# A change to a kernel

A Trainium2 kernel in raw Bass. Each change is traced through the code before it is run; then its result is given, and at the end why.

## The inputs

From the reference program:

~~~python
kernel_name = 'mk_gnn_ffn_d4_gnn_r16_9f5d5f'
~~~

The reference program's inputs, by name, type and shape:

~~~text
x: float32 [625, 768]
src: int32 [10000]
dst: int32 [10000]
edge_type_3: int32 [10000]
node_type_3: int32 [625]
L0_gnn_t: float32 []
L0_gnn_W1: float32 [768, 1536]
L0_gnn_b1: float32 [1536]
L0_gnn_bn_gamma: float32 [1536]
L0_gnn_bn_beta: float32 [1536]
L0_gnn_bn_mean: float32 [1536]
L0_gnn_bn_var: float32 [1536]
L0_gnn_W2: float32 [1536, 768]
L0_gnn_b2: float32 [768]
L0_ffn_gate_w: float32 [8, 768]
L0_ffn_w1: float32 [8, 768, 192]
L0_ffn_b1: float32 [8, 192]
L0_ffn_w2: float32 [8, 192, 768]
L0_ffn_b2: float32 [8, 768]
L1_gnn_W1: float32 [768, 768]
L1_gnn_b1: float32 [768]
L1_gnn_W2: float32 [768, 768]
L1_gnn_b2: float32 [768]
L1_ffn_router_w: float32 [8, 768]
L1_ffn_w1: float32 [8, 128, 768]
L1_ffn_w2: float32 [8, 768, 128]
L2_gnn_W1: float32 [1024, 768]
L2_gnn_att_src1: float32 [8, 128]
L2_gnn_att_dst1: float32 [8, 128]
L2_gnn_b1: float32 [1024]
L2_gnn_W2: float32 [768, 1024]
L2_gnn_att_src2: float32 [1, 768]
L2_gnn_att_dst2: float32 [1, 768]
L2_gnn_b2: float32 [768]
L2_ffn_slot_params: float32 [768, 8, 4]
L2_ffn_scale: float32 []
L2_ffn_W_down: float32 [8, 768, 96]
L2_ffn_b_down: float32 [8, 96]
L2_ffn_W_up: float32 [8, 96, 768]
L2_ffn_b_up: float32 [8, 768]
L3_gnn_node_emb: float32 [3, 128]
L3_gnn_w_rel1: float32 [3, 896, 896]
L3_gnn_w_root1: float32 [896, 896]
L3_gnn_b1: float32 [896]
L3_gnn_w_rel2: float32 [3, 896, 768]
L3_gnn_w_root2: float32 [896, 768]
L3_gnn_b2: float32 [768]
L3_gnn_w_rel3: float32 [3, 768, 768]
L3_gnn_w_root3: float32 [768, 768]
L3_gnn_b3: float32 [768]
L3_ffn_gate_w: float32 [8, 768]
L3_ffn_w1: float32 [8, 768, 192]
L3_ffn_b1: float32 [8, 192]
L3_ffn_w2: float32 [8, 192, 768]
L3_ffn_b2: float32 [8, 768]
~~~

## The kernel

This version passes the check below. Parts that the changes do not touch are left out, as marked.

~~~python
import numpy as np
import concourse.bass as bass
import concourse.mybir as mybir
from concourse.alu_op_type import AluOpType as ALU
from contextlib import ExitStack
f32, f32r = mybir.dt.float32, mybir.dt.float32r
bf16, i16, i32, u32 = mybir.dt.bfloat16, mybir.dt.int16, mybir.dt.int32, mybir.dt.uint32
ACT = mybir.ActivationFunctionType
AX = mybir.AxisListType
P = 128
NODES, D = 625, 768
NT, TN = 5, 125
NP = NODES + 1
CH = [(0, 314), (314, 312)]
KD = D // P
# ... lines 16 to 46 left out
HEADS, HEAD_DIM = 8, 128
# ... lines 48 to 50 left out
RING = 3
TURN_LAG = 2
LOW_LAG = 3
# ... lines 54 to 62 stand in the diff
CONSTS = 25
UP_UNITS = dict(g0=12, f0=12, f1=8, f3=12)
DOWN = {
    "g0d": (12, 384, 2, 2), "f0d": (12, 384, 2, 2), "g1a": (6, 384, 2, 2), "g1b": (6, 384, 2, 2),
    "f1d": (8, 384, 2, 2), "g2a": (6, 256, 4, 3), "g2b": (8, 384, 2, 2),
# ... lines 68 to 70 left out
def down_units(key):
    k, _, chunks, per = DOWN[key]
# ... lines 73 to 79 left out
FIRST_UNIT, at = {}, 0
for kind, key in SEQ_A + SEQ_B + SEQ_C:
    FIRST_UNIT[kind, key] = at
# ... lines 83 to 86 left out
COLS, at = {}, 0
# ... lines 88 to 91 left out
    at += n
NCOLS = at
def job_of(s, j):
# ... lines 95 to 107 stand in the diff
        user[b] = sem, value
        groups.append((label, idx))
        closing.append((label, idx))
    def give_back(label, n):
        spare.extend(where[label, i][0] for i in n)
    def turned_behind(label, sem, following, first=0, between=None):
        several(label, NT, sem, first)
# ... lines 115 to 117 left out
        for n in range(NT):
            add(label, NT + n, sem, first + NT + n + 1)
# ... lines 120 to 127 left out
    def several(label, n, sem, first=0, per=1):
        for i in range(n):
            add(label, i, sem, first + (i + 1) * per)
    def several_from(label, first, n, sem):
        for i in range(first, first + n):
            add(label, i, sem, i + 1)
    def sweep(label, before_last=()):
# ... lines 135 to 139 left out
    def ffn(f, tiles):
# ... lines 141 to 152 left out
                add(f + "_cB", j - lag, f + "_weighted", j - lag + 1)
        if f == "f1":
# ... lines 155 to 160 stand in the diff
    sweep("A", (("g0_maxT", 0, "g0_max_read", 1), ("g0_maxB", 0, "g0_maxB_read", 1)))
    for j in range(2 * KD):
# ... lines 163 to 172 left out
    several("g2_foldT", 1, "g2_fold_read")
    several("g1a", 2 * NT, "g1a_read")
# ... lines 175 to 192 stand in the diff
        if h < HEADS:
            several_from("g2p_agg", 2 * h, 2, "g2p_mean")
        if h == 0:
            pairs("g2p_uvT", 2)
        if h:
            several_from("g2p_outT", 2 * (h - 1), 2, "g2p_relu")
# ... lines 199 to 211 stand in the diff
            pairs("g2q_uvB", 0, 4)
        closing.extend(ends)
        give_back("g2b", range(c * NT, (c + 1) * NT))
# ... lines 215 to 242 left out
def families():
# ... lines 244 to 246 left out
        for layer, total in totals:
# ... lines 248 to 254 left out
    for kind in ("aggregated", "centre"):
        family(kind, each("f0 g1 f1 g2 f3", NT))
    for half in ("high", "low"):
        family("T_" + half, each("f0_x f1_x g2_x f2_x g3a_h g3b_h g3c_h f3_x", 2 * NT))
        for layer in "f0_x f1_x g2_x f2_x g3a_h g3b_h g3c_h f3_x".split():
# ... lines 260 to 264 left out
    for layer in "g0_x f0_x f1_x g2_x f2_x g3a_h g3b_h g3c_h f3_x".split():
# ... lines 266 to 269 left out
    for kind, n in (("routed", 1), ("routerT_read", 2), ("shifted", 1), ("exp", 1), ("probs", 1), ("combine", 4),
                    ("cT_pad", 1), ("combineT", NT), ("cpad_clear", 1)):
# ... lines 272 to 287 left out
    family("acc", each("g3a g3b g3c", 2 * NT * FEEDS))
    for kind, a, r in (("hot", 2 * ET, 2 * ET), ("hot_used", ET - SPANS, ET - SPANS), ("rounded", SPANS * NT, R_DRAINS),
# ... lines 290 to 296 stand in the diff
    for kind, n in (("rows_high", 2), ("rows_low", 2), ("colT_read", 2), ("fifth", 1)):
        family(kind, each("g2p g2q", n))
    return table
FAMILY = families()
def network(nc, x_in, edges_in, wa, wb, wc, cols_in, bias_in, rows_in, att_in, scalars_in, w_down_in,
            w_up_in, emb_in, types_in, w1_in, w2_in, heads_in, out):
    ctx = ExitStack()
    with ctx:
        sems = {}
        def S(event):
            name = FAMILY.get(event, (event, 0))[0]
            if name not in sems:
                sems[name] = ctx.enter_context(nc.semaphore(name))
            return sems[name]
        def E(event, count):
            return S(event), count + FAMILY.get(event, (event, 0))[1]
# ... lines 313 to 316 left out
        def up32(n):
            return -(-n // 32) * 32
# ... lines 319 to 324 left out
        def at_(name, shape, dt, off):
            return nc.alloc_sbuf_tensor_at(name, shape, dt, offset=off)
# ... lines 327 to 329 left out
        XT = region(2 * up32(K1 * NP * 4) + 64)
        HT = region(2 * 12 * NP * 4)
        NM = region(2 * NT * D1 * 4)
        xt_lo_off = XT + up32(K1 * NP * 4)
# ... lines 334 to 350 left out
        src_hot = at_("src_hot", [P, OSLOTS, NODES], bf16, XT)
        dst_hot = at_("dst_hot", [P, OSLOTS, CH[0][1]], bf16, XT + up32(OSLOTS * NODES * 2))
        msg = at_("msg", [TN, NT, D], f32, xt_lo_off)
        xT_full = at_("xT_full", [P, KD, NP], f32, xt_lo_off)
# ... lines 355 to 362 stand in the diff
        prob_early = [at_(f"prob_early{i}", [TN, NT, NP], f32, (ht_lo_off, HT)[i] + 7488) for i in range(2)]
        uB_early = [at_(f"uB_early{i}", [TN, 2, NP], f32, (ht_lo_off, HT)[i]) for i in range(2)]
        def prob_of(layer, h):
            return prob_early[h] if layer == "g2p" and h < 2 else prob[h % 2]
        def uB_of(layer, h):
            return uB_early[h] if layer == "g2p" and h < 2 else uB[h % 2]
# ... lines 369 to 386 left out
        TSLOTS = 6
        tmp_off = region(TSLOTS * CH[0][1] * 4)
# ... lines 389 to 428 left out
        a_cols, a_src5, a_max = sm(NT * 16), sm(NT * 8), sm(NT * 8)
# ... lines 430 to 433 left out
        emb = at_("emb", [RELS, TYPE_DIM], f32, tmp_off + 3200)
        rows_K = at_("rows_K", [P, NP], f32r, gat_small)
        uvT = [at_(f"uvT{i}", [40, NP], f32r, gat_small + (i + 1) * up32(NP * 4)) for i in range(2)]
        assert gat_small + 3 * up32(NP * 4) <= NM + 2 * NT * D1 * 4
        sel = at_("sel", [P, HEADS, P], f32r, ht_lo_off + 8 * NP * 4)
        uv = [at_(f"uv{i}", [TN, NT, 40], f32r, ht_lo_off + 8 * NP * 4 + 4096 + i * 800) for i in range(2)]
# ... lines 440 to 449 stand in the diff
        f2s = [NM]
        def f2_new(name, shape):
            off = f2s[0]
            f2s[0] += up32(int(np.prod(shape[1:])) * 4)
# ... lines 454 to 476 left out
        rounded = at_("rounded", [TN, NT, HALF], f32, tmp_off)
        assert NT * HALF * 4 <= TSLOTS * CH[0][1] * 4
        parts_off = XT + up32(OSLOTS * (NODES + 2 * HALF) * 2) + 704
        fraction_parts = at_("fraction_parts", [TN, NT, HALF], f32, up32(parts_off))
        assert up32(parts_off) + NT * HALF * 4 <= xt_lo_off
        fraction_sums = at_("fraction_sums", [TN, NT, HALF], f32, HT + 52224)
# ... lines 483 to 489 stand in the diff
        def r_view(buffer, d):
            s0, s1, wide = R_BANKS[d % R_RANKS]
# ... lines 492 to 500 left out
        def await_group(engine, label, i):
            engine.wait_ge(*E("group_closed", CLOSED[label, i] + 1))
# ... lines 503 to 517 left out
        def _(sp):
# ... lines 519 to 522 left out
            def load(first, src, width):
                def body(u, q, k):
                    sp.wait_ge(*E("unit_split", u - RING + 1))
# ... lines 526 to 531 left out
            sp.wait_ge(*E("g2_h2", 2 * NT))
# ... lines 533 to 547 left out
        def _(pool):
# ... lines 549 to 561 left out
            made = 5
            for q in range(4):
                rows = slice(32 * q, 32 * q + 4)
                for kind, a, b, first in ((0, 0, P, True), (1, 0, 64, True), (1, 64, P, False), (2, 0, P, False)):
                    pool.wait_ge(*E("consts", made))
# ... lines 567 to 572 left out
                pool.wait_ge(*E("consts", made))
# ... lines 574 to 576 left out
            pool.wait_ge(*E("consts", made))
            def split(width, before=0):
                def body(u, q, k):
                    pool.wait_ge(*E(f"raw_full{k}", 16 * q + 16))
                    if not (isinstance(u, int) and u < RING):
                        pool.wait_ge(*E("unit_used", u - RING + 1))
# ... lines 583 to 585 left out
                    pool.tensor_tensor(w_lo[:, k, 0:width], raw[:, k, 0:width], f(w_hi[:, k, 0:width]),
                                       ALU.subtract).then_inc(S("unit_split"), 1)
# ... lines 588 to 591 left out
            for u in range(RING, 2 * RING):
                split(UNIT)(u, u // RING, u % RING)
            pool.wait_ge(*E("g0_bias_full", 16))
            for n in range(NT):
                pool.wait_ge(*E("g0_doubled", n + 1))
                pool.tensor_tensor(x[0:TN, n], x[0:TN, n], bias[0:TN, 0:D], ALU.add).then_inc(S("g0_residual"), 1)
            shared = FIRST_UNIT["d", "g2a"] + ROUNDED_AT[4][0]
            n_shared = sum(len(units) for units in ROUNDED_AT.values())
            after = shared + n_shared
            ring_units(pool, 2 * RING, shared - 2 * RING, split(UNIT))
            for i, u in enumerate(range(shared, after)):
                k = u % RING
                pool.wait_ge(*E(f"raw_full{k}", 16 * (u // RING) + 16))
                pool.wait_ge(*E("unit_used", u - RING + 1))
                pool.wait_ge(*E("unit_rounded", i + 1))
                pool.tensor_tensor(w_lo[:, k, 0:UNIT], raw[:, k, 0:UNIT], f(w_hi[:, k, 0:UNIT]),
                                   ALU.subtract).then_inc(S("unit_split"), 1)
# ... lines 609 to 612 left out
        def _(act):
# ... lines 614 to 623 left out
            def tile_high(label, k, n):
                for i, (a, b) in ((2 * n, (0, 4)), (2 * n + 1, (4, k))):
                    await_group(act, label, i)
                    act.activation(xT_hi[:, a:b, n * TN:(n + 1) * TN],
                                   bank(label, i)[:, 0:(b - a) * TN].rearrange("p (k n) -> p k n", n=TN),
                                   ACT.Copy).then_inc(S(label + "_high"), 1)
# ... lines 630 to 632 left out
            def normal_rows(s):
                for n in range(NT + TURN_LAG):
                    if n < NT:
# ... lines 636 to 641 left out
                        if s == "g1":
                            act.wait_ge(*E("g1_xn", n + 1))
                            act.activation(nm_hi[:, n, 0:D], xn_g1[:, n], ACT.Copy).then_inc(S("g1_nodes_high"), 1)
                    if n >= TURN_LAG and s != "g1":
                        tile_high(s + "_xT", KD, n - TURN_LAG)
            def nodes_high(full, width, src, high, before=0):
                for n in range(NT):
                    act.wait_ge(*E(full, before + n + 1))
                    act.activation(nm_hi[:, n, 0:width], src[:, n, 0:width], ACT.Copy).then_inc(S(high), 1)
# ... lines 651 to 726 left out
            def product_high(n):
                act.wait_ge(*E("g0_num_full", n + 1))
                act.activation(nm_hi[:, n, 0:D], msg[:, n], ACT.Copy).then_inc(S("g0_num_high"), 1)
            for n in range(NT):
# ... lines 731 to 735 left out
                act.activation(e_hi[:, n], e_full[n % 2][:], ACT.Copy).then_inc(S("g0_exp_high"), 1)
# ... lines 737 to 743 left out
            act.activation(gates[:, :, 0], cols[:, COLS["f0_gate"][0]:COLS["f3_gate"][1]].rearrange(
                "p (k e) -> p k e", e=EXPERTS), ACT.Copy).then_inc(S("gates_high"), 1)
            def turned_rows():
                act.wait_ge(*E("g0_num_low", NT))
                for i in range(2 * NT):
                    n, (a, b) = i // 2, ((0, 4), (4, KD))[i % 2]
                    await_group(act, "g0_xT", i)
                    act.activation(xT_full[:, a:b, n * TN:(n + 1) * TN],
                                   bank("g0_xT", i)[:, 0:(b - a) * TN].rearrange("p (k n) -> p k n", n=TN),
                                   ACT.Copy).then_inc(S("g0_xT_copied"), 1)
# ... lines 754 to 796 left out
            act.activation(folded_1[:, :, 0:16], bank("g2_foldT", 0)[:, 0:16 * KD].rearrange("p (k c) -> p k c", c=16),
                           ACT.Copy).then_inc(S("g2_fold_high"), 1)
# ... lines 799 to 807 left out
            def rows_high(layer, c):
                c0, cn = CH[c]
# ... lines 810 to 822 stand in the diff
                    act.activation(uvT[half][:, a * TN:b * TN], bank(layer + "_uvT", i)[0:40, 0:(b - a) * TN], ACT.Copy
                                   ).then_inc(S(layer + "_uvT_read"), 1)
            def shifts(layer, h):
                for i in range(4):
                    c0, cn = CH[i % 2]
                    await_group(act, layer + "_uvB", 4 * h + i)
                    act.activation(uB_of(layer, h)[:, i // 2, c0:c0 + cn], bank(layer + "_uvB", 4 * h + i)[0:TN, 0:cn],
                                   ACT.Copy).then_inc(S(layer + "_uvB_read"), 1)
            def powers(layer, h, s):
                made = NT * h + s
                if s == 0:
                    act.wait_ge(*E(layer + "_uvB_read", 4 * h + 4))
                    act.wait_ge(*E(layer + "_fifth", 1))
                    if h >= 4:
                        await_group(act, "g2p_agg", 2 * (h - 2) + 1)
                if made >= 3:
                    act.wait_ge(*E(layer + "_greater", made - 2))
                act.activation(prob_of(layer, h)[:, s], uB_of(layer, h)[:, 0], ACT.Exp, bias=a_cols[0:TN, 16 * s + h:16 * s + h + 1])
                act.activation(lesser[:, made % 3], uB_of(layer, h)[:, 1], ACT.Exp,
                               bias=a_src5[0:TN, 8 * s + h:8 * s + h + 1]).then_inc(S(layer + "_powers"), 1)
            for i in range(4 * NT):
                n, c = i % NT, i // NT
                await_group(act, "g2a", i)
                act.activation(h1[:, n, 2 * c:2 * c + 2, 0:HEAD_DIM],
                               bank("g2a", i)[0:TN, 0:256].rearrange("p (h d) -> p h d", h=2), ACT.Copy
# ... lines 848 to 861 stand in the diff
                    act.wait_ge(*E("unit_used", u - RING + 1))
                    act.activation(w_hi[:, u % RING, 0:UNIT], raw[:, u % RING, 0:UNIT], ACT.Copy
                                   ).then_inc(S("unit_rounded"), 1)
            def head_out(h):
                for i, (a, b) in enumerate(((0, 4), (4, NT))):
                    await_group(act, "g2p_outT", 2 * h + i)
                    if h:
                        act.wait_ge(*E("g2p_low", h))
                    act.activation(head_T[:, a * TN:b * TN], bank("g2p_outT", 2 * h + i)[:, 0:(b - a) * TN],
# ... lines 871 to 883 stand in the diff
                for n in range(NT):
                    await_group(act, "g2b", c * NT + n)
                    act.activation(h2[:, n, 2 + c * 384:2 + (c + 1) * 384], bank("g2b", c * NT + n)[0:TN, 0:384], ACT.Copy
# ... lines 887 to 893 stand in the diff
            for s in range(NT):
                powers("g2q", 0, s)
# ... lines 896 to 911 left out
            act.dma_start(node_type_i[:], types_in.to_broadcast([RELS, NODES])).then_inc(S("types_loaded"), 16)
# ... lines 913 to 977 left out
        def _(dve):
# ... lines 979 to 983 left out
            TT, TS, STT = dve.tensor_tensor, dve.tensor_scalar, dve.scalar_tensor_tensor
# ... lines 985 to 1043 left out
            def clear_pad(name):
                dve.memset(f(xT_hi[:, :, NODES:NP]), 0.0).then_inc(S(name), 1)
                dve.memset(f(xT_lo[:, :, NODES:NP]), 0.0).then_inc(S(name), 1)
# ... lines 1047 to 1059 left out
            def split_destinations():
                link(TS(dst_adds[:], edge[:, 1], float(HALF), None, ALU.is_ge))
                TS(dst_place[:], dst_adds[:], -float(HALF), None, ALU.mult).then_inc(S("dst_split"), 1)
                dve.wait_ge(*E("dst_split", 1))
                TT(dst_place[:], dst_place[:], edge[:, 1], ALU.add).then_inc(S("dst_split"), 1)
                TS(dst_adds[:], dst_adds[:], FRACTION - 1.0, 1.0, ALU.mult, ALU.add).then_inc(S("dst_split"), 1)
# ... lines 1066 to 1069 left out
            def one_hots(label, source, target, during):
                def hot(label, source, t, k):
                    TS(src_hot[0:TN, k], iota[:, 0:NODES], source[:, t:t + 1], None, ALU.is_equal
                       ).then_inc(S(label + "_hot"), 1)
                    TS(dst_hot[0:TN, k], iota[:, 0:HALF + 1], dst_place[:, t:t + 1], dst_adds[:, t:t + 1],
                       ALU.is_equal, ALU.mult).then_inc(S(label + "_hot"), 1)
# ... lines 1076 to 1097 left out
                for span, (first, tiles) in enumerate(zip(SPAN_FIRST, SPAN_TILES)):
                    for t in range(OSLOTS):
                        if span:
                            if t < OSLOTS - 1:
                                dve.wait_ge(*E(label + "_hot_used", first - span + 1 - OSLOTS + t + 1))
# ... lines 1103 to 1108 left out
                    for q in range(1, tiles // OSLOTS):
                        for k in range(OSLOTS):
                            dve.wait_ge(*E(label + "_hot_used", first - span + (q - 1) * OSLOTS + k + 1))
# ... lines 1112 to 1173 left out
            def route(s):
# ... lines 1175 to 1228 left out
                if s != "f1":
                    dve.wait_ge(*E(s + "_rows_split", 1))
                    TS(bias8_signed[:], f(bias8_parts[:]), sign, None, ALU.mult).then_inc(S(s + "_rows_split"), 1)
# ... lines 1232 to 1234 left out
            def clear_before(s, event, count):
                dve.wait_ge(*E(event, count))
                dve.memset(cpad[:], 0.0).then_inc(S(s + "_cpad_clear"), 1)
                dve.memset(f(cT[:, NODES:NP]), 0.0).then_inc(S(s + "_cT_pad"), 1)
                clear_pad(s + "_xT_pad")
            def attention_begin():
                dve.memset(f(sel[:]), 0.0).then_inc(S("sel"), 1)
                dve.wait_ge(*E("sel", 1))
                for q in range(4):
                    at = slice(32 * q, 32 * q + 8)
                    dve.tensor_copy(sel[at], ident[at, at].unsqueeze(2).to_broadcast([8, HEADS, P])).then_inc(S("sel"), 1)
                for half in range(2):
                    dve.memset(f(uv[half][:, :, 8:32]), 0.0).then_inc(S("uv_pads"), 1)
                    dve.memset(f(uvT[half][:, NODES:NP]), 0.0).then_inc(S("uv_pads"), 1)
                dve.memset(f(folded_2[:]), 0.0).then_inc(S("second_folded"), 1)
                dve.wait_ge(*E("second_folded", 2 * HEADS + 1))
# ... lines 1251 to 1253 left out
                dve.wait_ge(*E("g2_masked", 2 * NT))
                dve.tensor_reduce(no_edge[0:TN], maskT[:], AX.X, ALU.max).then_inc(S("no_edge"), 1)
# ... lines 1256 to 1285 left out
            def messages(span, q):
                if (span, q) == (0, 3):
# ... lines 1288 to 1298 left out
                    TS(bn_s, col("bn_var"), 1e-5, None, ALU.add).then_inc(S("bn_var"), 1)
# ... lines 1300 to 1340 left out
            dve.memset(f(xT_hi[:, :, NODES:NP]), 0.0).then_inc(S("g0_xT_pad"), 1)
            dve.wait_ge(*E("g0_num_low", NT))
            dve.memset(xT_full[:, :, NODES:NP], 0.0).then_inc(S("g0_xT_pad"), 1)
# ... lines 1344 to 1390 left out
            def fold_second(kind):
                dve.wait_ge(*E("w2_loaded", 32))
                for k in range(HEADS):
                    made = kind * HEADS + k
                    if made >= 2:
                        dve.wait_ge(*E("second_folded", made - 1))
# ... lines 1397 to 1418 left out
            messages_low("g1b", "g1b_agg", KD)
            await_group(dve, "g1b_agg", 2 * KD - 1)
# ... lines 1421 to 1448 stand in the diff
                    TT(rows_K[64:P, c0:c0 + cn], bank(layer + "_rows", c)[0:64, 0:cn], f(rows_K[0:64, c0:c0 + cn]),
                       ALU.subtract).then_inc(S(layer + "_rows_low"), 1)
            scores = a_cols[0:TN].rearrange("p (n t e) -> p n t e", t=2, e=8)
            def score_columns(layer):
                for i, (a, b) in enumerate(((0, 4), (4, NT))):
# ... lines 1454 to 1459 left out
                TS(v8(a_src5), scores[:, :, 0], 0.2, None, ALU.mult).then_inc(S(layer + "_fifth"), 1)
            def shift_parts(layer, half, heads):
# ... lines 1462 to 1464 left out
                dve.wait_ge(*E(layer + "_max_done", NT * heads))
                link(TT(most, most, no_edge[0:TN].unsqueeze(2).to_broadcast([TN, NT, 4]), ALU.subtract))
                link(TT(most, most, target, ALU.add))
                link(STT(leaky, most, 0.2, most, ALU.mult, ALU.max))
                TT(both[:, :, 0:4], target, leaky, ALU.subtract)
# ... lines 1470 to 1477 stand in the diff
                        dve.wait_ge(*E(layer + "_powers", made + 1))
                        STT(pr[:, s], pr[:, s], 3.0, lesser[:, made % 3], ALU.min, ALU.max
                            ).then_inc(S(layer + "_greater"), 1)
                    if s:
# ... lines 1482 to 1497 stand in the diff
                total = prob8[0:TN, NT * h:NT * h + NT]
                def sums(i):
# ... lines 1500 to 1502 left out
                for i, (a, b) in enumerate(parts):
                    await_group(dve, "g2p_agg", 2 * h + i)
                    TS(total[:, a:b], sums(i)[:, :, HEAD_DIM], 1e-16, None, ALU.add).then_inc(S("g2p_sum"), 1)
# ... lines 1506 to 1509 left out
                for i, (a, b) in enumerate(parts):
                    TT(mean[:, h % 2, a:b], sums(i)[:, :, 0:HEAD_DIM],
                       total[:, a:b].unsqueeze(2).to_broadcast([TN, b - a, HEAD_DIM]), ALU.mult
                       ).then_inc(S("g2p_mean"), 1)
            def head_low(h):
# ... lines 1515 to 1521 stand in the diff
                if h == 3:
                    for half in (hT_hi, hT_lo):
                        dve.memset(f(half[:, 0:HEADS, NODES:NP]), 0.0).then_inc(S("hT_pads"), 1)
                if h >= 3:
                    head_low(h - 3)
            rows_low("g2q")
# ... lines 1528 to 1533 left out
            await_group(dve, "g2p_agg", 2 * HEADS - 1)
# ... lines 1535 to 1573 left out
            for n in range(NT):
                TS(xn[:, n], xn[:, n], sum8[0:TN, n:n + 1], None, ALU.mult).then_inc(S("f2_unit"), 1)
# ... lines 1576 to 1602 left out
            TS(logitsT[:, 0:NODES], logitsT[:, 0:NODES], row_sum[:], None, ALU.mult).then_inc(S("f2_dispatchT"), 1)
# ... lines 1604 to 1613 left out
            def relation_hot(t):
# ... lines 1615 to 1621 left out
                TS(r_src[0:TN, k], iota[:, 0:NODES], edge[:, 0, t:t + 1], None, ALU.is_equal).then_inc(S("R_hot"), 1)
# ... lines 1623 to 1632 left out
            TS(type_hot[:], node_type_i[:], rel_index[0:RELS], None, ALU.is_equal).then_inc(S("type_hot"), 1)
# ... lines 1634 to 1762 left out
        def _(pe):
            def open_bank(label, i):
                b, user = WHERE[label, i]
                if user:
                    pe.wait_ge(*E(*user))
                return banks[b]
            closed = [0]
            def close(ins, label, i):
                assert CLOSED[label, i] == closed[0], (label, i)
                closed[0] += 1
                ins.then_inc(S("group_closed"), 1)
# ... lines 1774 to 1793 left out
            def up(s, j):
# ... lines 1795 to 1797 left out
                if c == 0:
                    pe.wait_ge(*E("unit_split", u + 1))
# ... lines 1800 to 1805 left out
                if c:
                    pe.drain().then_inc(S("unit_used"), 1)
            def down(key, label, lhs_hi, lhs_lo, ready, feed=0, seed=None, after=None, tile_ready=None, turn=None,
                     beside=None):
                kt, cw, chunks, per = DOWN[key]
                for c in range(chunks):
# ... lines 1812 to 1814 left out
                    for k, n in order:
                        u, pos = divmod(feed * kt * chunks + c * kt + k, per)
                        u += FIRST_UNIT["d", key]
                        w = slice(pos * cw, (pos + 1) * cw)
                        if pos == 0 and n == 0:
                            pe.wait_ge(*E("unit_split", u + 1))
# ... lines 1821 to 1834 left out
                        if pos == per - 1 and n == NT - 1:
                            if k == kt - 1:
                                last = pe.drain()
                            last.then_inc(S("unit_used"), 1)
# ... lines 1839 to 1847 left out
            def gather(label, k, counts_of, nodes, needed):
                for j in range(2 * k):
                    ft, (c0, cn) = j // 2, CH[j % 2]
                    dst = open_bank(label, j)
                    for half in (nm_hi, nm_lo):
                        for s in range(NT):
                            if needed(j, s):
                                pe.wait_ge(*E(nodes + ("_high" if half is nm_hi else "_low"), needed(j, s)))
# ... lines 1856 to 1893 left out
            def expert_layer(s, tiles, gate):
# ... lines 1895 to 1905 left out
                for j in range(jobs + EXPERT_LAG):
# ... lines 1907 to 1929 left out
                    if j >= EXPERT_LAG:
                        i = j - EXPERT_LAG
                        m, (c0, cn) = i // 2, CH[i % 2]
                        q, kind = (m // 3, m % 3) if tiles == 12 else (m // 2, 2 * (m % 2))
# ... lines 1934 to 2020 left out
            def score_rows(layer, c, folded, hi, lo, k):
                c0, cn = CH[c]
                dst = open_bank(layer + "_rows", c)
# ... lines 2024 to 2026 left out
                close(last, layer + "_rows", c)
            def source_broadcast(layer, h):
# ... lines 2029 to 2038 stand in the diff
                    for n in range(a, b):
                        last = pe.transpose(dst[0:TN, (n - a) * P:(n - a + 1) * P], f(rows_K[:, n * TN:(n + 1) * TN]),
                                            ident[:])
                    close(last, layer + "_colT", i)
            def shift_rows(layer, half):
                pe.wait_ge(*E(layer + "_uv", half + 1))
# ... lines 2045 to 2049 left out
            def shift_broadcast(layer, h):
                pe.wait_ge(*E(layer + "_uvT_read", 2 * (h // 4) + 2))
                for i in range(4):
                    c0, cn = CH[i % 2]
                    dst = open_bank(layer + "_uvB", 4 * h + i)
                    close(pe.matmul(dst[0:TN, 0:cn], sel[0:40, 4 * (i // 2) + h % 4, 0:TN], uvT[h // 4][:, c0:c0 + cn],
                                    start=True, stop=True), layer + "_uvB", 4 * h + i)
            pe.wait_ge(*E("g2_xT_pad", 2))
            pe.wait_ge(*E("fold_pads", 3))
            pe.wait_ge(*E("g2_fold_read", 1))
            pe.wait_ge(*E("sel", 5))
# ... lines 2061 to 2086 stand in the diff
                    for h in SOURCES_AT.get(i, ()):
                        source_broadcast("g2p", h)
                    if i == COLUMNS_AT:
                        score_columns("g2p")
                    if i == SHIFTS_AT:
# ... lines 2092 to 2122 left out
            def last_scores(c, k):
                if (c, k) == LAST_ROWS:
                    pe.wait_ge(*E("g2p_low", HEADS))
# ... lines 2126 to 2135 left out
            down("g2b", "g2b", hT_hi, hT_lo, lambda k: pe.wait_ge(*E("g2p_low", k + 1)), beside=last_scores)
            pe.wait_ge(*E("g2_h2", NT))
            pe.wait_ge(*E("h2_ones", 1))
            for i in range(2 * NT):
                n, c = i % NT, i // NT
                at = slice(386 * c, 386 + 384 * c)
                if i == NT:
                    pe.wait_ge(*E("g2_h2", 2 * NT))
# ... lines 2144 to 2236 left out
            for key, k, ready in (("g3a", K1, "g3_xn"), ("g3b", K1, "g3b_nodes"), ("g3c", KD, "g3c_nodes")):
# ... lines 2238 to 2248 left out
                for r in range(RELS):
# ... lines 2250 to 2253 left out
                    first = 2 * k * r
                    down(key, f"{key}_rel{r}", xT_hi, xT_lo,
                         lambda t: pe.wait_ge(*E(key + "_low", first + 2 * t + 2)), feed=r + 1,
# ... lines 2257 to 2264 left out
def down_slices(w, key):
    k, cw, chunks, per = DOWN[key]
# ... lines 2267 to 2269 left out
def laid_out(i):
# ... lines 2271 to 2301 left out
    def pairs(v):
        return v.reshape(4, 2, D)[:, [0, 0, 1, 1, 0, 1]].reshape(-1, D)
# ... lines 2304 to 2332 left out
~~~

## The check

Each version is built for the chip and then run in the instruction-level simulator with its race detector on. The run must end, and the outputs must be finite and agree with the reference within bounds. A version can fail by a data race, a semaphore race, a deadlock, NaN or inf, wrong values, a read of memory that it has not written, or a refusal by the build. The simulator fills memory that was never written with NaN and refuses most reads of bytes that still belong to an earlier tile.

## Change 1, to the kernel above

~~~diff
--- before.py
+++ after.py
@@ -54,9 +54,11 @@
 SMALL = 608
 EXPERT_LAG = 5
 ROWS_AT = {1: 0, 2: 1}
-SOURCES_AT = {3: (0, 1), 5: (2,), 7: (3,), 9: (4,), 11: (5,), 13: (6,), 16: (7,)}
-COLUMNS_AT, SHIFTS_AT, FIRST_SHIFT, NEXT_SHIFT = 4, 11, 13, 17
-ROUNDED_AT = {4: (3, 4), 9: (5, 6), 14: (7,)}
+SOURCES_AT = {3: (0, 1), 5: (2,), 7: (3,), 8: (4,), 10: (5,), 12: (6,), 14: (7,)}
+COLUMNS_AT, SHIFTS_AT, FIRST_SHIFT, NEXT_SHIFT = 4, 10, 11, 15
+ROUNDED_AT = {3: (3,), 4: (4,), 8: (5,), 9: (6,)}
+HALF_ROWS, LATER_ROWS = 314, 312
+SOURCE_BANKS = ((4, 5), (6, 7))
 LAST_ROWS, LAST_SOURCES, LAST_SHIFTS, LAST_SHIFT = (0, 4), (0, 6), (1, 1), (1, 3)
 LN_EPS = 1e-5
 FAR = -2.0 ** 100
@@ -95,13 +97,17 @@
     if s == "g0" and j < 6:
         return j % 3, j // 3
     return j // 2, j % 2
+def half_tiles(c):
+    first = [(0, 0), (0, 1), (1, 0), (1, 1)] if c == 0 else [(0, 0), (1, 0), (0, 1), (1, 1)]
+    return first + [(2, 0), (2, 1), (3, 0), (4, 0), (3, 1), (4, 1)]
 def plan_groups():
     groups = []
     where = {}
     closing = []
     spare, user = list(range(8)), {}
-    def add(label, idx, sem, value, held=False):
-        b = spare.pop(0)
+    def add(label, idx, sem, value, held=False, b=None):
+        b = spare[0] if b is None else b
+        spare.remove(b)
         if not held:
             spare.append(b)
         where[label, idx] = b, user.get(b)
@@ -155,6 +161,9 @@
             turned_behind("f1_down", "f1_x", "g2")
         else:
             several(f + "_down", 2 * NT, f + "_x")
+    def sources(layer, h, at):
+        for c in range(2):
+            add(layer + "_asB", 2 * h + c, layer + "_max_done", NT * (h + 1), b=at[c])
     def pairs(label, first=0, n=2):
         for i in range(first, first + n):
             add(label, i, label + "_read", i + 1)
@@ -175,18 +184,29 @@
     several("g1b_agg", 2 * KD, "g1b_low")
     turned_behind("g1b", "g1_x", "f1", between=lambda: several("g2_maskT", 2 * NT, "g2_masked"))
     ffn("f1", 8)
-    for i in range(4 * NT):
-        add("g2a", i, "g2_h1", i + 1)
-        if i in ROWS_AT:
-            add("g2p_rows", ROWS_AT[i], "g2p_rows_low", ROWS_AT[i] + 1)
-        for h in SOURCES_AT.get(i, ()):
-            pairs("g2p_asB", 2 * h)
-        if i == COLUMNS_AT:
-            pairs("g2p_colT")
-        if i == SHIFTS_AT:
-            pairs("g2p_uvT")
-        if i in (FIRST_SHIFT, NEXT_SHIFT):
-            pairs("g2p_uvB", 0 if i == FIRST_SHIFT else 4, 4)
+    for c in range(4):
+        for n, half in half_tiles(c):
+            i = c * NT + n
+            if half == 0:
+                add("g2a", i, "g2_h1", i + 1)
+                closing.pop()
+                continue
+            closing.append(("g2a", i))
+            if i in ROWS_AT:
+                add("g2p_rows", ROWS_AT[i], "g2p_rows_low", ROWS_AT[i] + 1)
+            if i == min(SOURCES_AT):
+                spare = [b for b in spare if b not in (4, 5, 6, 7)]
+            for h in SOURCES_AT.get(i, ()):
+                spare.extend(SOURCE_BANKS[h % 2])
+                sources("g2p", h, SOURCE_BANKS[h % 2])
+                spare = [b for b in spare if b not in (4, 5, 6, 7)]
+            if i == COLUMNS_AT:
+                pairs("g2p_colT")
+            if i == SHIFTS_AT:
+                pairs("g2p_uvT")
+            if i in (FIRST_SHIFT, NEXT_SHIFT):
+                pairs("g2p_uvB", 0 if i == FIRST_SHIFT else 4, 4)
+    spare.extend((4, 5, 6, 7))
     for h in range(HEADS + 1):
         if h + 2 < HEADS:
             pairs("g2p_uvB", 4 * (h + 2), 4)
@@ -199,13 +219,13 @@
     for c in range(2):
         opened = len(closing)
         for n in range(NT):
-            add("g2b", c * NT + n, "g2_h2", c * NT + n + 1, held=True)
+            add("g2b", c * NT + n, "g2_h2", c * NT + n + 1, held=True, b=n)
         ends = closing[opened:]
         del closing[opened:]
         if c == 0:
             for i in range(2):
                 add("g2q_rows", i, "g2q_rows_low", i + 1)
-            pairs("g2q_asB")
+            sources("g2q", 0, SOURCE_BANKS[1])
             pairs("g2q_colT")
         else:
             pairs("g2q_uvT")
@@ -290,7 +310,7 @@
                        ("whole", NT, R_RANKS), ("settled", SPANS * NT, R_DRAINS), ("counts_ready", NT, R_RANKS),
                        ("fraction", LASTS, R_RANKS)):
         family(kind, [("A", a), ("R", r)])
-    for kind, n in (("asB_read", 2), ("max_done", NT), ("uvB_read", 4), ("greater", NT), ("powers", NT), ("prob", NT)):
+    for kind, n in (("max_done", NT), ("uvB_read", 4), ("greater", NT), ("powers", NT), ("prob", NT)):
         family(kind, [("g2p", n * HEADS), ("g2q", n)])
     for kind, n in (("uvT_read", 2), ("uv", 1)):
         family(kind, [("g2p", 2 * n), ("g2q", n)])
@@ -355,8 +375,8 @@
         HD = HEAD_DIM + 2
         h1 = at_("h1", [TN, NT, HEADS, HD], f32, NM)
         mask_off = NM + NT * HEADS * HD * 4
-        maskT = at_("maskT", [TN, NT, NP], bf16, mask_off)
-        gat_small = mask_off + up32(NT * NP * 2)
+        maskT = at_("maskT", [TN, NT, 2 * HALF_ROWS], bf16, mask_off)
+        gat_small = mask_off + up32(NT * 2 * HALF_ROWS * 2)
         h2 = at_("h2", [TN, NT, 2 + D], f32, NM)
         prob = [at_(f"prob{i}", [TN, NT, NP], f32, XT + i * up32(NT * NP * 4)) for i in range(2)]
         uB = [at_(f"uB{i}", [TN, 2, NP], f32, XT + 2 * up32(NT * NP * 4) + i * up32(2 * NP * 4)) for i in range(2)]
@@ -440,10 +460,10 @@
         w1_last = at_("w1_last", [P, 2, D], f32, tmp_off)
         att_1 = at_("att_1", [P, HEADS, 2 * HEADS], f32, tmp_off + 6144)
         fold_T = at_("fold_T", [2 * HEADS, D], f32, HT + 52224)
-        asB = at_("asB", [TN, 2, NP], f32, tmp_off)
         mean = at_("mean", [TN, 2, NT, HEAD_DIM], f32, tmp_off)
-        edge_scores = [at_("edge_scores0", [TN, NP], f32, xt_lo_off + up32(KD * NP * 4)),
-                       at_("edge_scores1", [TN, NP], f32, tmp_off + up32(2 * NP * 4))]
+        lead = KD * NP - KD * NP // 8 * 8
+        edge_scores = [at_(f"edge_scores{i}", [TN, lead + 2 * HALF_ROWS], f32, (xt_lo_off, XT)[i] + (KD * NP - lead) * 4)
+                       [:, lead:].rearrange("p (t c) -> p t c", t=2) for i in range(2)]
         head_T = at_("head_T", [P, NODES], f32, ht_lo_off + 8 * NP * 4 + 4096 + 1632)
         e_full = [at_(f"e_full{i}", [TN, D], f32, HT + 46080 + i * 3072) for i in range(2)]
         logits = at_("logits", [TN, NT, D], f32, HT + 15360)
@@ -483,7 +503,9 @@
         dst_place = at_("dst_place", [TN, ET], f32, XT + up32(OSLOTS * (NODES + 2 * HALF) * 2) + 64)
         dst_adds = at_("dst_adds", [TN, ET], f32, XT + up32(OSLOTS * (NODES + 2 * HALF) * 2) + 64 + 320)
         type_hot = at_("type_hot", [RELS, NODES], f32, tmp_off + 3712)
-        banks = [ctx.enter_context(nc.psum_tensor(f"bank{b}", [P, 512], f32)) for b in range(8)]
+        banks = [ctx.enter_context(nc.psum_tensor(f"bank{b}", [P, 512], f32)) for b in range(4)]
+        sources_in = [ctx.enter_context(nc.psum_tensor(f"banks{a}{b}", [P, 2, 512], f32)) for a, b in SOURCE_BANKS]
+        banks += [pair[:, c] for pair in sources_in for c in range(2)]
         block = ctx.enter_context(nc.Block())
         def bank(label, i):
             return banks[WHERE[label, i][0]]
@@ -810,13 +832,6 @@
                 await_group(act, layer + "_rows", c)
                 act.activation(rows_K[0:64, c0:c0 + cn], bank(layer + "_rows", c)[0:64, 0:cn], ACT.Copy
                                ).then_inc(S(layer + "_rows_high"), 1)
-            def source_rows(layer, h):
-                for c, (c0, cn) in enumerate(CH):
-                    await_group(act, layer + "_asB", 2 * h + c)
-                    if h >= 2:
-                        act.wait_ge(*E(layer + "_max_done", NT * (h - 1)))
-                    act.activation(asB[:, h % 2, c0:c0 + cn], bank(layer + "_asB", 2 * h + c)[0:TN, 0:cn],
-                                   ACT.Copy).then_inc(S(layer + "_asB_read"), 1)
             def shift_rows(layer, half):
                 for i, (a, b) in ((2 * half, (0, 4)), (2 * half + 1, (4, NT))):
                     await_group(act, layer + "_uvT", i)
@@ -848,14 +863,14 @@
                                ).then_inc(S("g2_h1"), 1)
                 if i in ROWS_AT:
                     rows_high("g2p", ROWS_AT[i])
-                for h in SOURCES_AT.get(i, ()):
-                    source_rows("g2p", h)
                 if i == SHIFTS_AT:
                     shift_rows("g2p", 0)
-                if i == FIRST_SHIFT:
-                    shifts("g2p", 0)
+                if i in (FIRST_SHIFT, NEXT_SHIFT):
+                    shifts("g2p", 0 if i == FIRST_SHIFT else 1)
                 if FIRST_SHIFT <= i < FIRST_SHIFT + NT:
                     powers("g2p", 0, i - FIRST_SHIFT)
+                if i > NEXT_SHIFT:
+                    powers("g2p", 1, i - NEXT_SHIFT - 1)
                 for r in ROUNDED_AT.get(i, ()):
                     u = FIRST_UNIT["d", "g2a"] + r
                     act.wait_ge(*E(f"raw_full{u % RING}", 16 * (u // RING) + 16))
@@ -871,13 +886,14 @@
                                    ACT.Relu, bias=col("g2_b1", h)).then_inc(S("g2p_relu"), 1)
                 act.wait_ge(*E("g2p_relu", 2 * h + 2))
                 act.activation(hT_hi[:, h, 0:NODES], head_T[:], ACT.Copy).then_inc(S("g2p_high"), 1)
-            for h in range(1, HEADS + 3):
+            powers("g2p", 1, NT - 1)
+            for h in range(2, HEADS + 3):
                 if h < HEADS:
                     shifts("g2p", h)
+                    for s in range(NT):
+                        powers("g2p", h, s)
                     if h == 2:
                         shift_rows("g2p", 1)
-                    for s in range(NT):
-                        powers("g2p", h, s)
                 if h >= 3:
                     head_out(h - 3)
             def second_rows(c):
@@ -887,7 +903,6 @@
                                    ).then_inc(S("g2_h2"), 1)
             for c in range(2):
                 rows_high("g2q", c)
-            source_rows("g2q", 0)
             second_rows(0)
             shift_rows("g2q", 0)
             shifts("g2q", 0)
@@ -1421,28 +1436,37 @@
             for s in range(NT):
                 at = slice(s * TN, (s + 1) * TN)
                 TT(adj[:, s, at], f(adj[:, s, at]), ident[0:TN, 0:TN], ALU.subtract).then_inc(S("no_self_loops"), 1)
-            dve.memset(maskT[:, :, NODES:NP], FAR)
+            dve.memset(maskT[:, :, 2 * HALF_ROWS - 1:2 * HALF_ROWS], FAR)
             def edge_mask():
                 for i in range(2 * NT):
                     d, (a, b) = i // 2, ((0, 4), (4, NT))[i % 2]
                     await_group(dve, "g2_maskT", i)
-                    TS(maskT[:, d, a * TN:b * TN], bank("g2_maskT", i)[0:TN, 0:(b - a) * TN], 0.0, FAR,
-                       ALU.is_equal, ALU.mult).then_inc(S("g2_masked"), 1)
+                    later = HALF_ROWS - LATER_ROWS
+                    if a == 0:
+                        TS(maskT[:, d, 0:HALF_ROWS], bank("g2_maskT", i)[0:TN, 0:HALF_ROWS], 0.0, FAR,
+                           ALU.is_equal, ALU.mult)
+                    lead = max(LATER_ROWS - a * TN, 0)
+                    TS(maskT[:, d, later + a * TN + lead:later + b * TN], bank("g2_maskT", i)[0:TN, lead:(b - a) * TN],
+                       0.0, FAR, ALU.is_equal, ALU.mult).then_inc(S("g2_masked"), 1)
             clear_before("f1", "g1b_low", 2 * KD)
             add_to_nodes("g1", "g1b", dinv, edge_mask, normal_tile("f1"))
             expert_layer("f1", 8, normal_tile("g2"))
             for n in range(NT - LOW_LAG, NT):
                 turned_low("g2", n)
             dve.memset(h1[:, :, :, HEAD_DIM:HD], 1.0).then_inc(S("h1_ones"), 1)
+            def greatest_score(layer, h, d):
+                made = NT * h + d
+                if made >= 2:
+                    dve.wait_ge(*E(layer + "_max_done", made - 1))
+                dve.tensor_tensor_reduce(edge_scores[made % 2], sources_of(layer, h)[0:TN, :, 0:HALF_ROWS],
+                                         maskT[:, d].rearrange("p (t c) -> p t c", t=2), 1.0, -3e38, ALU.add, ALU.max,
+                                         a_max[0:TN, 8 * d + h:8 * d + h + 1]).then_inc(S(layer + "_max_done"), 1)
             def greatest_scores(layer, h):
-                dve.wait_ge(*E(layer + "_asB_read", 2 * h + 2))
+                await_group(dve, layer + "_asB", 2 * h + 1)
                 for d in range(NT):
-                    made = NT * h + d
-                    if made >= 2:
-                        dve.wait_ge(*E(layer + "_max_done", made - 1))
-                    dve.tensor_tensor_reduce(edge_scores[made % 2][:], asB[:, h % 2], maskT[:, d], 1.0, -3e38,
-                                             ALU.add, ALU.max, a_max[0:TN, 8 * d + h:8 * d + h + 1]
-                                             ).then_inc(S(layer + "_max_done"), 1)
+                    greatest_score(layer, h, d)
+            def sources_of(layer, h):
+                return sources_in[h % 2] if layer == "g2p" else sources_in[1]
             def rows_low(layer):
                 for c, (c0, cn) in enumerate(CH):
                     dve.wait_ge(*E(layer + "_rows_high", c + 1))
@@ -1470,8 +1494,10 @@
                 link(STT(both[:, :, 4:8], target, 0.2, leaky, ALU.mult, ALU.subtract))
                 link(dve.tensor_copy(uv[half][:, :, 0:8], both))
                 TT(uv[half][:, :, 32:40], both, f(uv[half][:, :, 0:8]), ALU.subtract).then_inc(S(layer + "_uv"), 1)
-            def weights_of_edges(layer, h):
+            def weights_of_edges(layer, h, beside=None):
                 pr = prob_of(layer, h)
+                if beside is not None:
+                    await_group(dve, layer + "_asB", 2 * beside + 1)
                 for s in range(NT + 1):
                     made = NT * h + s
                     if s < NT:
@@ -1482,16 +1508,18 @@
                         dve.wait_ge(*E(layer + "_greater", made))
                         STT(pr[:, s - 1], pr[:, s - 1], 3.0, f(adj[:, s - 1]), ALU.min, ALU.mult
                             ).then_inc(S(layer + "_prob"), 1)
+                    if beside is not None and s < NT:
+                        greatest_score(layer, beside, s)
             rows_low("g2p")
             dve.wait_ge(*E("no_edge", 1))
-            for h in range(HEADS):
+            for h in range(HEADS - 2):
                 greatest_scores("g2p", h)
                 if h == 1:
                     score_columns("g2p")
                 if h == 3:
                     shift_parts("g2p", 0, 4)
-                if h == 5:
-                    weights_of_edges("g2p", 0)
+            for h in range(2):
+                weights_of_edges("g2p", h, beside=HEADS - 2 + h)
             shift_parts("g2p", 1, HEADS)
             def head_mean(h):
                 parts = ((0, 3), (3, NT))
@@ -1515,7 +1543,7 @@
                 dve.wait_ge(*E("g2p_high", h + 1))
                 TT(hT_lo[:, h, 0:NODES], head_T[:], f(hT_hi[:, h, 0:NODES]), ALU.subtract).then_inc(S("g2p_low"), 1)
             for h in range(HEADS + 3):
-                if 0 < h < HEADS:
+                if 1 < h < HEADS:
                     weights_of_edges("g2p", h)
                 if 1 <= h <= HEADS:
                     head_mean(h - 1)
@@ -2029,10 +2057,11 @@
                 if h == 0:
                     pe.wait_ge(*E(layer + "_rows_high", 2))
                     pe.wait_ge(*E(layer + "_rows_low", 2))
-                for c, (c0, cn) in enumerate(CH):
+                for c in range(2):
+                    c0 = c * LATER_ROWS
                     dst = open_bank(layer + "_asB", 2 * h + c)
-                    close(pe.matmul(dst[0:TN, 0:cn], sel[:, h, 0:TN], rows_K[:, c0:c0 + cn], start=True, stop=True),
-                          layer + "_asB", 2 * h + c)
+                    close(pe.matmul(dst[0:TN, 0:HALF_ROWS], sel[:, h, 0:TN], rows_K[:, c0:c0 + HALF_ROWS],
+                                    start=True, stop=True), layer + "_asB", 2 * h + c)
             def score_columns(layer):
                 for i, (a, b) in enumerate(((0, 4), (4, NT))):
                     dst = open_bank(layer + "_colT", i)
@@ -2061,26 +2090,31 @@
             pe.wait_ge(*E("uv_pads", 4))
             kt, cw, chunks, per = DOWN["g2a"]
             for c in range(chunks):
-                for n in range(NT):
+                opened = {}
+                for n, half in half_tiles(c):
                     i = c * NT + n
-                    if c == 0:
-                        pe.wait_ge(*E("g2_xT_low", 2 * n + 2))
-                    dst = open_bank("g2a", i)
+                    if half == 0:
+                        if c == 0:
+                            pe.wait_ge(*E("g2_xT_low", 2 * n + 2))
+                        opened[n] = open_bank("g2a", i)
+                    dst = opened[n]
                     at = slice(n * TN, (n + 1) * TN)
-                    for k in range(kt):
-                        u, pos = divmod(c * kt + k, per)
-                        u += FIRST_UNIT["d", "g2a"]
+                    u = 2 * c + half + FIRST_UNIT["d", "g2a"]
+                    if n == 0:
+                        pe.wait_ge(*E("unit_split", u + 1))
+                    for pos in range(per):
+                        k = half * per + pos
                         w = slice(pos * cw, (pos + 1) * cw)
-                        if n == 0 and pos == 0:
-                            pe.wait_ge(*E("unit_split", u + 1))
                         last = three(dst[0:TN, 0:cw], xT_hi[:, k, at], xT_lo[:, k, at], w_hi[:, u % RING, w],
                                      w_lo[:, u % RING, w], k == 0, k == kt - 1)
-                        if k == kt - 1:
-                            close(last, "g2a", i)
-                        if n == NT - 1 and pos == per - 1:
-                            if k == kt - 1:
-                                last = pe.drain()
-                            last.then_inc(S("unit_used"), 1)
+                    if half == 1:
+                        close(last, "g2a", i)
+                    if n == NT - 1:
+                        if half == 1:
+                            last = pe.drain()
+                        last.then_inc(S("unit_used"), 1)
+                    if half == 0:
+                        continue
                     if i in ROWS_AT:
                         pe.wait_ge(*E("g2_xT_low", (6, 2 * NT)[ROWS_AT[i]]))
                         score_rows("g2p", ROWS_AT[i], folded_1, xT_hi, xT_lo, KD)
~~~

### Trace

1. The diff in its order:
- Constants: `SOURCES_AT`, `COLUMNS_AT`, the shift points, `ROUNDED_AT` (units 3 to 6, formerly 3 to 7), and new `HALF_ROWS`, `LATER_ROWS`, `SOURCE_BANKS`.
- `half_tiles`, and `add` with a chosen bank. `sources` pins asB groups to banks 4/5 and 6/7, freed by `max_done`.
- The g2a plan is by half tile, g2b sits on banks 0 to 4, and g2q asB on 6 and 7.
- The family `asB_read` goes.
- `maskT` grows to [TN, NT, 628] and `gat_small` moves.
- `asB` goes, and `edge_scores` move to the XT and xt_lo tails.
- Banks 4 to 7 become two [P, 2, 512] PSUM tensors.
- ACT: `source_rows` goes, and the powers of head 1 come earlier.
- DVE: mask writes, a max read straight from PSUM, and heads 6 and 7 interleaved with `weights_of_edges`.
- PE: asB matmuls of 314 columns, and g2a by half tiles.

2. Mask layout. `later` = 314 - 312 = 2. For a = 0, the first TS fills 0:314 from bank 0:314. Then `lead` = 312 and the second fills 314:502 from bank 312:500. For a = 4, `lead` = 0 and 502:627 comes from bank 0:125. The memset fills 627. All 628 columns are written once. The first TS carries no increment, but it is followed on the same engine by the TS that increments `g2_masked`, and the Trainium skill's PSUM page calls the VectorE queue strict FIFO. Nodes 312 and 313 appear twice, harmless under a maximum. The second asB matmul reads rows_K 312:626, which ends at NP, so mask and sources line up.

3. `edge_scores`. KD*NP = 3756 and `lead` = 3756 - 3752 = 4. The tensor starts at byte 15008, the used view at 15024, and it ends at 15024 + 2512 = 17536. xT for g2 uses six tiles, which end at 15024. Does slot 1 collide with prob[1], at XT + 12544 to 25064? That buffer first serves head 3. For g2q, DVE has already awaited the last `g2p_agg` group in `head_mean(7)`, so PE has finished reading prob[1]. Slot 0 lies over uB[1] just as its former place in xt_lo did. No finding here.

4. `maskT` moves `gat_small` from 6272 to 6304 bytes past `mask_off`, which is 32 bytes. D1 is left out, so the total cannot be formed; the growth is small.

5. Operand legality of the new max. `sources_of(layer, h)[0:TN, :, 0:HALF_ROWS]` is one PSUM input over two banks, with the mask in SBUF and the output in SBUF. VectorE may take one tensor from PSUM, and the advanced details page says one instruction may read several banks. The [2, 314] shapes agree on all three operands.

6. Reuse of source banks. Head 2 opens banks 4 and 5 behind `max_done` 5, head 6 behind 25, head 7 behind 30. DVE makes heads 0 to 5 in its first loop, so 30 is reached without heads 6 or 7. `weights_of_edges(0, beside=6)` then awaits asB 13, closed after i = 12, and head 7 awaits asB 15, closed after i = 14. The powers of head 0 run at ACT i = 11 to 15 and need the uvB groups of i = 11. That chain has no cycle.

7. Half tiles. Can a source bank be the bank of a g2a group still open? At i = 3 the group of i = 4 has its first half written and is not closed. If its bank were among 4 to 7, PE would wait for `g2_h1` 5 ahead of its own close. The order of `spare` on entry depends on left-out lines, so this stays open and is not used.

8. Units of g2a. `DOWN["g2a"]` is (6, 256, 4, 3), so 24 / 3 = 8 units, G to G+7, with G = `FIRST_UNIT["d", "g2a"]`. PE takes `2 * c + half`: c = 0 uses G and G+1, c = 1 uses G+2 and G+3, c = 3 uses G+6 and G+7. `unit_used` is incremented at n = 4 for each half, in order. The count is still eight.

9. Who rounds those units? ACT executes `for r in ROUNDED_AT.get(i, ())` with `u = FIRST_UNIT["d", "g2a"] + r`, writes `w_hi[:, u % RING, 0:UNIT]` and increments `unit_rounded`. After the change it does G+3 at i = 3, G+4 at i = 4, G+5 at i = 8 and G+6 at i = 9.

10. Does Pool take the same units? Its unchanged line is `shared = FIRST_UNIT["d", "g2a"] + ROUNDED_AT[4][0]`. Before, entry 4 was `(3, 4)`, so `shared` = G+3, `n_shared` = 5, and the range was G+3 to G+7. Now entry 4 is `(4,)`: `shared` = G+4, `n_shared` = 4, and the range is G+4 to G+7. No hunk touches the Pool block; the hunks go from the bank allocation straight to the ACT code. The two engines are off by one unit.

11. Consequence at G+3. `ring_units(pool, 2 * RING, shared - 2 * RING, split(UNIT))` now includes G+3. `split` waits `raw_full` and `unit_used`, with no wait on `unit_rounded`, and its subtract reads `f(w_hi[:, k, 0:width])`. ACT, for the same unit, waits the same raw load and `unit_used` G+1, then writes that same slot. Neither waits on the other. Pool's read of `w_hi[:, (G+3) % 3]` and ACT's write there are therefore unordered. PE too reads the slot after `unit_split` G+4, an increment that no longer implies ACT has written.

12. Consequence at G+4. Pool's i = 0 waits `unit_rounded` 1, which ACT reaches with G+3. It then reads the `w_hi` slot of G+4 while ACT's write of G+4 is only covered by `unit_rounded` 2. This is again a read with no order to its write. G+5 and G+6 repeat the shift.

13. Consequence at G+7. Pool waits `unit_rounded` 4, given by G+6, and subtracts from `w_hi` slot (G+7) % 3. ACT never rounds G+7, and the shared loop only subtracts, so that slot still holds the high half of G+4. PE would multiply the wrong weights for chunk 3, which gives wrong values. The counts of `unit_rounded` and `unit_split` still reach 4 and G+8, so this slip causes no hang.

14. Ranking. The unordered accesses at G+3 come first: PE has passed the first half of tile 4, ACT is at i = 3, and Pool is splitting the same unit. They do not depend on timing, since no wait links ACT's write to Pool's read. Stale G+7 weights would follow as wrong values, and the bank question in step 7 remains unproved; even there ACT reaches its G+3 write, because group 3 closes before the source broadcasts. The forecast is a data race on `w_hi` between ACT and Pool.

Verdict before the run: it fails with a data race (chance of passing: 3 in 100).

### Result

The version failed with a data race.

~~~text
RaceCondition: Single-core race (core 0)
WRITE(w_hi_92) without proper synchronization with prior op WRITE(w_hi_92) which is Pool instruction #197, but this WRITE is only synchronized with Pool instructions through #194.
Prior Instruction I-468 :  PL TensorTensor wait:S[unit_used]>=77 out=[dt.float32r@w_hi_92_set+896:[[2688, 128], [1, 768]]] in=[dt.float32@raw_91_set+896:[[2688, 128], [1, 768]], dt.float32@ones_r_99_set:[[128, 128], [0, 768]]] op=AluOpType.mult  update:S[unit_high]++1
Current Instruction I-1394 : ACT Activation wait:S[unit_used]>=77 out=[dt.float32r@w_hi_92_set+896:[[2688, 128], [1, 768]]] in=[dt.float32@raw_91_set+896:[[2688, 128], [1, 768]], 0, 1, 0] func=ActivationFunctionType.Copy  update:S[copied]++1
~~~

## Trying a fix

Steps 10 and 11 found this at G+3. Both instructions wait for `unit_used` 77 and write `w_hi` at +896, slot 1: Pool in `split`, ACT in its rounding. The message names the write pair. `shared` must start at `ROUNDED_AT[3][0]`, leaving ACT's four units to ACT.

~~~diff
--- before.py
+++ after.py
@@ -618,5 +618,5 @@
                 pool.wait_ge(*E("g0_doubled", n + 1))
                 pool.tensor_tensor(x[0:TN, n], x[0:TN, n], bias[0:TN, 0:D], ALU.add).then_inc(S("g0_residual"), 1)
-            shared = FIRST_UNIT["d", "g2a"] + ROUNDED_AT[4][0]
+            shared = FIRST_UNIT["d", "g2a"] + ROUNDED_AT[3][0]
             n_shared = sum(len(units) for units in ROUNDED_AT.values())
             after = shared + n_shared
~~~

The shared range becomes G+3 to G+6, the units ACT rounds, and each subtract waits for its own `unit_rounded`. `after` becomes G+7, which Pool likely splits whole in the left-out lines. The risks are a left-out count that still assumes five rounded units, and the bank order of step 7. Both are less likely than agreement, since `n_shared` is computed. Chance of passing: 80 in 100.

The patched version deadlocked.

~~~text
DeadlockException: Deadlock detected!
simulate(): machine quiescent with 51 timeline(s) still parked — deadlock:
  core 0 I-10539: parked on DeviceAcquire { device: Engine { engine: PE, component: WAIT_STAGE }, role: OTHER, parts: DeviceParts { mask: 65535, mode: 0 } }
  core 0 I-10539: parked on SemWait { wait: SyncWait { sync_type: semaphore, id: 171, ant_name: Some("g2_h1"), wait_mode: sem_ge_imm, wait_value: Some(17), wait_reg: None }, receive_overhead_ns: 29 }
  core 0 I-10540: parked on DeviceAcquire { device: Engine { engine: PE, component: WAIT_STAGE }, role: OTHER, parts: DeviceParts { mask: 65535, mode: 0 } }
  core 0 I-10541: parked on DeviceAcquire { device: Engine { engine: PE, component: WAIT_STAGE }, role: OTHER, parts: DeviceParts { mask: 65535, mode: 0 } }
[cut]
~~~

### A second try, on top of the first

The first fault is gone; the run deadlocks at another it hid. The message, cut after PE's first rows, shows PE waiting for `g2_h1` 17, the release of `g2a` group 16. After i = 3 only banks 0 to 3 rotate. In chunk 3 `half_tiles` opens groups 15 and 16, then closes 15, and at i = 15, `NEXT_SHIFT`, four `g2p_uvB` groups open. The first two take the other banks, the third that of 15, the fourth that of 16. PE therefore waits for a copy of a group whose second half it has yet to issue. At i = 10 two `g2p_uvT` groups fit beside open group 11; at i = 11 none is open. The repair must close 15 before 16 opens: chunk 3 takes chunk 0's order. Moving `NEXT_SHIFT` would leave out powers of head 1.

~~~diff
--- before.py
+++ after.py
@@ -99,5 +99,5 @@
     return j // 2, j % 2
 def half_tiles(c):
-    first = [(0, 0), (0, 1), (1, 0), (1, 1)] if c == 0 else [(0, 0), (1, 0), (0, 1), (1, 1)]
+    first = [(0, 0), (0, 1), (1, 0), (1, 1)] if c in (0, 3) else [(0, 0), (1, 0), (0, 1), (1, 1)]
     return first + [(2, 0), (2, 1), (3, 0), (4, 0), (3, 1), (4, 1)]
 def plan_groups():
~~~

At i = 15 no `g2a` group is open. The fourth `g2p_uvB` group takes the bank of 15 and waits for `g2_h1` 16, which ACT gives before `shifts`. Group 16 then waits for `uvB_read` 5 behind closed groups. Plan and PE share `half_tiles`, and unit G+7 is only needed one half tile sooner. The bank order afterwards is unchanged. A left-out count or a later race hidden by the deadlock remains the risk. Chance of passing: 77 in 100.

The patched version passed the check.

The run confirms the two patches together: values agree with the reference and the deadlock is gone; it was not run on a chip. Both slips are cured: the first patch puts Pool's G+3 back behind ACT's `unit_rounded`, as before the change, and the second only changes an order. Chunk 3 gives up one interleaving: tile 1's first half no longer stands before tile 0's second, so PE needs G+7 sooner. `add` still returns an open `g2a` group's bank at its opening; holding it until the close would guard other shift points, such as `SHIFTS_AT`. By the printed code it would also keep the bank of 16 from the fourth `g2p_uvB` group, so the second try's "must" is too strong. Its remark on `NEXT_SHIFT` holds for a later value only: at 14, with the rest of the ACT code as it is, the last powers of head 1 would be made twice.

## Why change 1 failed

Two rules decide the case, both from the code. Each g2a unit needs one engine to write its `w_hi` slot: ACT takes the units in `ROUNDED_AT`, and Pool leaves out the `n_shared` units from `shared` on. Before the change entry 4 was `(3, 4)`, so Pool's `shared` met ACT's first unit.

PE must issue the rest of an open group before it waits for that group's release. Unless the group is held, `add` returns a bank to `spare` when the group opens. Before the change that was harmless, since each g2a group was finished before any other opened. With half tiles a group stays open while others open, and four of them go once round the four banks left.

By the code a chip could be harmed (not run): Pool may subtract for G+4 before ACT writes that unit's high half, and then the two halves do not sum to the raw weight. No engine rounds G+7, so its slot keeps G+4's high half.

The trace in hindsight. The forecast was right about the first fault. Steps 9 to 11 decided it: ACT and Pool both take G+3. Step 11 named Pool's read of `w_hi` against ACT's write; the reported pair is two writes, Pool's in left-out lines.

One step overstates: step 13 says that the stale G+7 slot gives wrong weights and wrong values (step 14 repeats it), but Pool's subtract takes that same stale half from the raw weight, so the two halves still sum to about the raw weight; a loss of precision is what the printed lines support there. In the patched version the shared range ends before G+7. That Pool then rounds G+7 itself rests on left-out lines; the passing run agrees with it.

Step 7 asked whether a group could be handed the bank of an open g2a group, but only for the source banks at i = 3, and stopped at left-out lines. The same question at i = 15 needs no order on entry: four banks rotate, groups 15 and 16 hold two, and four more groups open. The first try's run showed that deadlock.

To carry over. When a table that divides units between two engines is re-keyed, recompute every unchanged expression that indexes it, and list for each unit which engine writes its slot. When groups stay open while others open, count the banks left at every such point.
